# Graph network layers with attention over edges sorted by node

A Trainium2 kernel in raw Bass, and a series of changes to it. Each change is traced through the code, then its result is given.

The kernel lays 53125 edges out as 128 partitions by 416 indices, counts them per node with one-hot matmuls, and scatters whole records into order by one endpoint, once per endpoint. `load_edges` brings the endpoints and features into SBUF and builds `e.rec`, `e.key`, `e.lane16` and `e.tile16`; `count_edges` and `place_nodes` compute where each node's edges begin. `move_edges` walks 52 groups of 8 edge indices in double-buffered tiles: the scalar engine copies records into `rec`, the tensor and vector engines work out places, and gpsimd scatters the rows. Later stages gather node rows along the sorted edges, form running sums or attention terms by scans, and apply linear layers and norms. Each stage is one block of per-engine streams; counted semaphores order the engines and transfers inside it, and the end of the block separates the engines' work from the next stage.

## The inputs

The reference program's inputs, by name, type and shape:

~~~text
x: float32 [3125, 64]
src: int32 [53125]
dst: int32 [53125]
edge_attr_2: float32 [53125, 2]
edge_attr_32: float32 [53125, 32]
L0_gnn_W1n: float32 [64, 128]
L0_gnn_b1n: float32 [128]
L0_gnn_W1r: float32 [64, 128]
L0_gnn_Wl1: float32 [64, 128]
L0_gnn_bl1: float32 [128]
L0_gnn_W2n: float32 [128, 64]
L0_gnn_b2n: float32 [64]
L0_gnn_W2r: float32 [128, 64]
L0_gnn_Wl2: float32 [128, 64]
L0_gnn_bl2: float32 [64]
L1_gnn_k_w: float32 [4, 16, 16]
L1_gnn_q_w: float32 [4, 16, 16]
L1_gnn_v_w: float32 [4, 16, 16]
L1_gnn_wkn_w1: float32 [16, 32]
L1_gnn_wkn_b1: float32 [16]
L1_gnn_wkn_w2: float32 [16, 16]
L1_gnn_wkn_b2: float32 [16]
L1_gnn_wkl_w: float32 [16, 16]
L1_gnn_wkl_b: float32 [16]
L1_gnn_wvn_w1: float32 [16, 32]
L1_gnn_wvn_b1: float32 [16]
L1_gnn_wvn_w2: float32 [16, 16]
L1_gnn_wvn_b2: float32 [16]
L1_gnn_wvl_w: float32 [16, 16]
L1_gnn_wvl_b: float32 [16]
L1_gnn_cen_w: float32 [64, 64]
L1_gnn_cen_b: float32 [64]
L1_gnn_out_w: float32 [64, 64]
L1_gnn_out_b: float32 [64]
L2_gnn_weight: float32 [64, 64]
L2_gnn_bias: float32 [64]
L3_gnn_W_kqv: float32 [64, 192]
L3_gnn_b_kqv: float32 [192]
L3_gnn_W_edge: float32 [2, 64]
L3_gnn_b_edge: float32 [64]
L3_gnn_W_att1: float32 [96, 32]
L3_gnn_b_att1: float32 [32]
L3_gnn_W_att2: float32 [32, 1]
L3_gnn_b_att2: float32 [1]
L3_gnn_W_out: float32 [64, 64]
L3_gnn_b_out: float32 [64]
L3_gnn_bn_gamma: float32 [64]
L3_gnn_bn_beta: float32 [64]
~~~

## The kernel

This version passes the check below. Parts that the changes do not touch are left out, as marked.

~~~python
from contextlib import ExitStack
import concourse.bass as bass
from concourse import mybir
ALU = mybir.AluOpType
ACT = mybir.ActivationFunctionType
F32 = mybir.dt.float32
BF16 = mybir.dt.bfloat16
I32 = mybir.dt.int32
AX = mybir.AxisListType.X
P = 128
N, E = 3125, 53125
NT = -(-N // P)
NP = NT * P
CH = 416
EP = CH * P
HALF = EP // 2
PAD = NP - 1
D = 64
U = 8
G = CH // U
FAR = -1.0e30
LN2 = 0.6931471805599453
EPS = 1e-5
SRC, DST = 0, 1
def done(k):
    return k + 3
def freed(k):
    return k + 1
def flat(ap):
    return ap.rearrange("p a b -> p (a b)")
class Parts:
    pass
class Stage:
    def __init__(self, nc, ctx, name):
        self.nc, self.ctx, self.name, self.sems = nc, ctx, name, []
    def sb(self, name, shape, dt=F32):
        return self.ctx.enter_context(self.nc.sbuf_tensor(f"{self.name}_{name}", shape, dt))
    def ps(self, name, shape, dt=F32):
        return self.ctx.enter_context(self.nc.psum_tensor(f"{self.name}_{name}", shape, dt))
    def sem(self, name):
        self.sems.append(self.ctx.enter_context(self.nc.semaphore(f"{self.name}_{name}")))
        return self.sems[-1]
    def gather_sem(self, name):
        return self.nc.alloc_semaphore(f"{self.name}_{name}")
    def sb2(self, name, shape, dt=F32):
        return [self.sb(f"{name}{b}", shape, dt) for b in range(2)]
    def ps2(self, name, shape, dt=F32):
        return [self.ps(f"{name}{b}", shape, dt) for b in range(2)]
    def sem2(self, name):
        return [self.sem(f"{name}{b}") for b in range(2)]
    def block(self):
        self.ctx.callback(self.clear)
        return self.ctx.enter_context(self.nc.Block())
# ... lines 54 to 57 left out
class Steps:
    def __init__(self, eng, sem, at=0):
        self.eng, self.sem, self.n = eng, sem, at
    def __call__(self, ins):
        self.n += 1
        ins.then_inc(self.sem, 1)
        self.eng.wait_ge(self.sem, self.n)
def each_group(eng, body):
    with eng.Fori(0, G // 2 - 1) as i:
        for b in range(2):
            body(2 * i + b, b, i, True)
    for b in range(2):
        body(G - 2 + b, b, G // 2 - 1, b == 0)
def make_constants(nc, name, k):
    with ExitStack() as ctx:
        at = Stage(nc, ctx, name)
        col_i = at.sb("col_i", [P, P], I32)
        row_i = at.sb("row_i", [P, P], I32)
        row_f = at.sb("row_f", [P, P])
        iotas = at.sem("iotas")
        made = at.sem("made")
        block = at.block()
        @block.gpsimd
        def _(pool):
            nc.gpsimd.iota(col_i[:], pattern=[[1, P]], base=0, channel_multiplier=0).then_inc(iotas, 1)
            nc.gpsimd.iota(row_i[:], pattern=[[0, P]], base=0, channel_multiplier=1).then_inc(iotas, 1)
        @block.vector
        def _(dve):
            step = Steps(dve, made)
            dve.wait_ge(iotas, 2)
            step(nc.vector.tensor_copy(k.count[:], col_i[:]))
            step(nc.vector.tensor_copy(row_f[:], row_i[:]))
            step(nc.vector.tensor_scalar(k.spare[:], k.count[:, 0:NT], float(P), float(EP), ALU.mult, ALU.add))
            step(nc.vector.tensor_tensor(k.spare[:], k.spare[:], row_f[:, 0:NT], ALU.add))
            step(nc.vector.memset(k.zeros[:], 0.0))
            step(nc.vector.tensor_tensor(k.before[:], row_f[:], k.count[:], ALU.is_lt))
            step(nc.vector.tensor_tensor(k.upto[:], row_f[:], k.count[:], ALU.is_le))
            step(nc.vector.tensor_tensor(k.ident[:], row_f[:], k.count[:], ALU.is_equal))
            step(nc.vector.memset(k.ones[:], 1.0))
            step(nc.vector.tensor_copy(k.ones16[:], k.ones[:]))
            step(nc.vector.tensor_copy(k.ident16[:], k.ident[:]))
            step(nc.vector.tensor_copy(k.lanes16[:], k.count[:]))
            step(nc.vector.tensor_scalar(k.tiles16[:], k.count[:, 0:NT], float(P), None, ALU.mult))
            step(nc.vector.tensor_scalar(k.later16[:], k.before[:], -1.0, -2.0 ** 14, ALU.add, ALU.mult))
def load_edges(nc, name, src, dst, attr, column, width, e):
    per, left = E // P, E % P
    assert per + 1 == CH
    with ExitStack() as ctx:
        at = Stage(nc, ctx, name)
        ends = at.sb("ends", [P, 2, CH], I32)
        feat = at.sb("feat", [P, CH, width - 2])
        lane, tile = at.sb("lane", [P, CH], I32), at.sb("tile", [P, CH], I32)
        loaded, padded, packed, split = at.sem("loaded"), at.sem("padded"), at.sem("packed"), at.sem("split")
        block = at.block()
        a = attr.rearrange("e f -> (e f)")
        f = width - 2
        @block.vector
        def _(dve):
            nc.vector.memset(ends[:, :, per:CH], PAD).then_inc(padded, 1)
            nc.vector.memset(feat[:, per:CH, :], 0.0).then_inc(padded, 1)
            dve.wait_ge(loaded, 16 * 6)
            key = ends[:, column, :]
            nc.vector.tensor_scalar(lane[:], key, P - 1, None, ALU.bitwise_and).then_inc(split, 1)
            nc.vector.tensor_scalar(tile[:], key, 7, None, ALU.logical_shift_right).then_inc(split, 1)
            nc.vector.tensor_copy(e.key[:], key)
            for c in (SRC, DST):
                nc.vector.tensor_copy(e.rec[:, :, c], ends[:, c, :])
            dve.wait_ge(split, 2)
            nc.vector.tensor_copy(e.lane16[:], lane[:])
            nc.vector.tensor_scalar(e.tile16[:], tile[:], float(P), None, ALU.mult)
        @block.scalar
        def _(act):
            act.wait_ge(loaded, 16 * 6)
            nc.scalar.copy(e.rec[:, :, 2:width].bitcast(F32), feat[:])
        @block.sync
        def _(sp):
            sp.wait_ge(padded, 2)
            for c, ap in ((SRC, src), (DST, dst)):
                sp.dma_start(ends[:, c, 0:per], ap[0:per * P].rearrange("(p j) -> p j", p=P)).then_inc(loaded, 16)
                sp.dma_start(ends[0:left, c, per:CH], ap[per * P:E].rearrange("(p j) -> p j", j=1)).then_inc(loaded, 16)
            sp.dma_start(feat[:, 0:per, :], a[0:per * P * f].rearrange("(p j f) -> p j f", p=P, f=f)).then_inc(loaded, 16)
            sp.dma_start(feat[0:left, per:CH, :], a[per * P * f:E * f].rearrange("(p j f) -> p j f", p=left, f=f)).then_inc(loaded, 16)
class Counting:
    def __init__(self, at, nc, k, e, r):
        self.nc, self.k, self.e, self.r = nc, k, e, r
        self.lanes, self.tiles = at.sb2("counted_lanes", [P, U, P], BF16), at.sb2("counted_tiles", [P, U, NT], BF16)
        self.count_ps = at.ps("count_ps", [P, 512])
        self.tiles_hot, self.hot, self.counted = at.sem("counted_tiles_hot"), at.sem("counted_hot"), at.sem("counted")
    def dve_start(self, dve):
        dve.sem_inc(self.hot, 2)
    def dve(self, dve, g, b):
        nc, k, e = self.nc, self.k, self.e
        dve.wait_ge(self.counted, freed(g))
        nc.vector.tensor_tensor(self.tiles[b][:], e.tile16[:, bass.ds(g * U, U)].unsqueeze(2).to_broadcast([P, U, NT]),
                                k.tiles16[:].unsqueeze(1).to_broadcast([P, U, NT]), ALU.is_equal).then_inc(self.tiles_hot, 1)
        nc.vector.tensor_tensor(self.lanes[b][:], e.lane16[:, bass.ds(g * U, U)].unsqueeze(2).to_broadcast([P, U, P]),
                                k.lanes16[:].unsqueeze(1).to_broadcast([P, U, P]), ALU.is_equal).then_inc(self.hot, 1)
    def dve_end(self, dve):
        dve.wait_ge(self.counted, done(G - 1))
        self.nc.vector.tensor_copy(self.r.count[:], self.count_ps[:, 0:NT])
    def pe_start(self, pe):
        pe.sem_inc(self.counted, 2)
        self.nc.tensor.matmul(self.count_ps[:, 0:NT], self.k.ones[:], self.k.zeros[:, 0:NT], start=True, stop=True, skip_group_check=True)
    def pe(self, pe, g, b):
        pe.wait_ge(self.tiles_hot, g + 1)
        pe.wait_ge(self.hot, done(g))
        for u in range(U):
            last = self.nc.tensor.matmul(self.count_ps[:, 0:NT], self.lanes[b][:, u, :], self.tiles[b][:, u, :], start=False, stop=True, skip_group_check=True)
        last.then_inc(self.counted, 1)
def count_edges(nc, name, k, e, r, sync_beside, scalar_beside):
    with ExitStack() as ctx:
        at = Stage(nc, ctx, name)
        counting = Counting(at, nc, k, e, r)
        block = at.block()
        @block.sync
        def _(sp):
            sync_beside(sp)
        @block.scalar
        def _(act):
            scalar_beside(act)
        @block.vector
        def _(dve):
            counting.dve_start(dve)
            with dve.Fori(0, G // 2) as i:
                for b in range(2):
                    counting.dve(dve, 2 * i + b, b)
            counting.dve_end(dve)
        @block.tensor
        def _(pe):
            counting.pe_start(pe)
            with pe.Fori(0, G // 2) as i:
                for b in range(2):
                    counting.pe(pe, 2 * i + b, b)
def place_nodes(nc, name, k, r):
    with ExitStack() as ctx:
# ... lines 193 to 198 left out
        def _(dve):
            step = Steps(dve, stepped)
            dve.wait_ge(summed, 2)
            step(nc.vector.tensor_tensor_scan(tile_upto[:], sums_ps[:, 0:NT], k.zeros[:, 0:NT], 0.0, ALU.add, ALU.add))
            step(nc.vector.tensor_tensor(ends[:], tile_upto[:], sums_ps[:, 0:NT], ALU.subtract))
            step(nc.vector.tensor_tensor(ends[:], ends[:], ends_ps[:, 0:NT], ALU.add))
            step(nc.vector.tensor_tensor(starts[:], ends[:], r.count[:], ALU.subtract))
            step(nc.vector.tensor_copy(r.place[:], starts[:]))
            step(nc.vector.tensor_scalar(r.some[:], r.count[:], 1.0, None, ALU.min))
            step(nc.vector.tensor_tensor(tile_upto[:], starts[:], k.spare[:], ALU.subtract))
            step(nc.vector.tensor_tensor(tile_upto[:], tile_upto[:], r.some[:], ALU.mult))
            step(nc.vector.tensor_tensor(r.first[:], tile_upto[:], k.spare[:], ALU.add))
            step(nc.vector.tensor_scalar(r.last[:], ends[:], -1.0, 0.0, ALU.add, ALU.max))
            step(nc.vector.tensor_scalar(starts[:], starts[:], float(HALF), None, ALU.is_lt))
            step(nc.vector.tensor_scalar(ends[:], ends[:], float(HALF), None, ALU.is_gt))
            step(nc.vector.tensor_tensor(r.crosses[:], starts[:], ends[:], ALU.mult))
        @block.tensor
        def _(pe):
            nc.tensor.matmul(ends_ps[:, 0:NT], k.upto[:], r.count[:], start=True, stop=True).then_inc(summed, 1)
            nc.tensor.matmul(sums_ps[:, 0:NT], k.ones[:], r.count[:], start=True, stop=True).then_inc(summed, 1)
def move_edges(nc, name, k, e, width, r, out, other=None):
    T = NT
    with ExitStack() as ctx:
        at = Stage(nc, ctx, name)
        rec = at.sb2("rec", [P, U, width], I32)
        digits = at.sb2("digits", [P, 2, U], BF16)
        lanes, tiles = at.sb2("lanes", [P, U, P], BF16), at.sb2("tiles", [P, U, T], BF16)
        turned = at.sb2("turned", [P, U, P], BF16)
        base, base_high, base_rest = at.sb("base", [P, U, T]), at.sb2("base_high", [P, U, T], BF16), at.sb2("base_rest", [P, U, T], BF16)
        same, picked = at.sb2("same", [P, U, P], BF16), at.sb("picked", [P, U, T])
        place = at.sb2("place", [P, U], I32)
        gate = at.sb("gate", [P, 2])
        before_ps, look_ps = at.ps2("before_ps", [P, 512]), at.ps2("look_ps", [P, 512])
        turn_ps, key_ps = at.ps("turn_ps", [P, U, P], BF16), at.ps("key_ps", [P, U, P])
        moved = [at.gather_sem(f"moved{b}") for b in range(2)]
        tiles_hot, hot, held, grouped, turned_in = at.sem("tiles_hot"), at.sem("hot"), at.sem("held"), at.sem("grouped"), at.sem("turned_in")
        based, advanced, compared, looked, picks, placed = (
            at.sem("based"), at.sem("advanced"), at.sem("compared"), at.sem("looked"), at.sem("picks"), at.sem("placed"))
        gated, sent, rec_in, lanes_turned, rounded = at.sem("gated"), at.sem("sent"), at.sem("rec_in"), at.sem("lanes_turned"), at.sem("rounded")
        counting = Counting(at, nc, k, other.e, other.r) if other else None
        block = at.block()
        before = lambda b: before_ps[b][:, 0:U * T].rearrange("p (u t) -> p u t", u=U)
        look = lambda b: look_ps[b][:, 0:U * T].rearrange("p (u t) -> p u t", u=U)
        @block.sync
        def _(sp):
            sp.sem_inc(sent, 2)
            with sp.Fori(0, G // 2) as i:
                for b in range(2):
                    sp.wait_ge(moved[b], 16 * U * (i + 1))
                    sp.sem_inc(sent, 1)
        @block.scalar
        def _(act):
            def hold_digits(g, b):
                nc.scalar.copy(digits[b][:, 0, :], e.lane16[:, bass.ds(g * U, U)]).then_inc(held, 1)
                nc.scalar.copy(digits[b][:, 1, :], e.tile16[:, bass.ds(g * U, U)]).then_inc(held, 1)
            act.sem_inc(turned_in, 2)
            hold_digits(0, 0)
            def body(g, b, i, more):
                act.wait_ge(looked, freed(g))
                act.wait_ge(lanes_turned, g + 1)
                nc.scalar.copy(turned[b][:], turn_ps[:]).then_inc(turned_in, 1)
                if more:
                    act.wait_ge(grouped, done(g - 1))
                    hold_digits(g + 1, 1 - b)
                act.wait_ge(sent, freed(g))
                nc.scalar.copy(rec[b][:].bitcast(F32), e.rec[:, bass.ds(g * U, U), :].bitcast(F32)).then_inc(rec_in, 1)
            each_group(act, body)
        @block.tensor
        def _(pe):
            def group(g, b):
                pe.wait_ge(advanced, freed(g))
                pe.wait_ge(tiles_hot, g + 1)
                pe.wait_ge(hot, done(g))
                pe.wait_ge(turned_in, done(g - 1))
                for u in range(U):
                    last = nc.tensor.transpose(turn_ps[:, u, :], lanes[b][:, u, :], k.ident16[:])
                last.then_inc(lanes_turned, 1)
                for u in range(1, U):
                    for earlier in range(u):
                        nc.tensor.matmul(before(b)[:, u, :], lanes[b][:, earlier, :], tiles[b][:, earlier, :], start=(earlier == 0), stop=(earlier == u - 1))
                for u in range(U):
                    nc.tensor.matmul(before(b)[:, 0, :], lanes[b][:, u, :], tiles[b][:, u, :], start=(u == 0), stop=(u == U - 1))
                pe.wait_ge(compared, done(g - 1))
                pe.wait_ge(held, 2 * g + 2)
                for h in range(2):
                    nc.tensor.matmul(flat(key_ps[:, 4 * h:4 * h + 4, :]), k.ident16[:], k.later16[:].unsqueeze(1).to_broadcast([P, 4, P]),
                                     start=True, stop=True, skip_group_check=True)
# ... lines 286 to 351 left out
        def _(pool):
            nc.gpsimd.memset(gate[:], 0.0).then_inc(gated, 1)
            with pool.Fori(0, G // 2) as i:
                for b in range(2):
                    g = 2 * i + b
                    pool.wait_ge(gated, g + 1)
                    pool.wait_ge(rec_in, g + 1)
                    pool.wait_ge(placed, done(g))
                    nc.gpsimd.tensor_tensor(gate[:, 0:1], gate[:, 1:2], gate[:, 1:2], ALU.add).then_inc(gated, 1)
                    for u in range(U):
                        nc.gpsimd.indirect_dma_start(out=out, out_offset=bass.IndirectOffsetOnAxis(ap=place[b][:, u:u + 1], axis=0),
                                                     in_=rec[b][:, u, :], in_offset=None).then_inc(moved[b], 16)
def mark_segments(nc, name, record, column, width, keep_row, far_row):
    with ExitStack() as ctx:
        at = Stage(nc, ctx, name)
        here, keep, far = at.sb("here", [P, CH, width], I32), at.sb("keep", [P, CH]), at.sb("far", [P, CH])
        prior = at.sb("prior", [P, 2], I32)
        loaded, cleared, marked, fars, stored = at.sem("loaded"), at.sem("cleared"), at.sem("marked"), at.sem("fars"), at.sem("stored")
        block = at.block()
        @block.sync
        def _(sp):
            sp.dma_start(here[:], record.rearrange("(p j) w -> p j w", p=P)).then_inc(loaded, 16)
            sp.wait_ge(cleared, 1)
            sp.dma_start(prior[1:P, :], record.rearrange("(p j) w -> p j w", p=P)[0:P - 1, CH - 1, 0:2]).then_inc(loaded, 16)
            sp.wait_ge(fars, 1)
            sp.dma_start(keep_row.rearrange("(p j) -> p j", p=P), keep[:]).then_inc(stored, 16)
            sp.dma_start(far_row.rearrange("(p j) -> p j", p=P), far[:]).then_inc(stored, 16)
            sp.wait_ge(stored, 32)
        @block.vector
        def _(dve):
            nc.vector.memset(prior[:], -1).then_inc(cleared, 1)
            dve.wait_ge(loaded, 32)
            nc.vector.tensor_tensor(keep[:, 1:CH], here[:, 1:CH, column], here[:, 0:CH - 1, column], ALU.is_equal).then_inc(marked, 1)
            nc.vector.tensor_tensor(keep[:, 0:1], here[:, 0:1, column], prior[:, column:column + 1], ALU.is_equal).then_inc(marked, 1)
            dve.wait_ge(marked, 2)
            nc.vector.tensor_scalar(far[:], keep[:], -1.0, -FAR, ALU.add, ALU.mult).then_inc(fars, 1)
def order_edges(nc, k, names, src, dst, attrs, columns, widths, known, outs, sync_beside, scalar_beside):
    with ExitStack() as ctx:
        edges = []
        for name, attr, column, width, r in zip(names, attrs, columns, widths, known):
            at = Stage(nc, ctx, name)
            e = Parts()
            e.rec, e.key = at.sb("all_rec", [P, CH, width], I32), at.sb("all_key", [P, CH])
            e.lane16, e.tile16 = at.sb("all_lane", [P, CH], BF16), at.sb("all_tile", [P, CH], BF16)
            load_edges(nc, f"{name}_load", src, dst, attr, column, width, e)
            other = Parts()
            other.e, other.r = e, r
            edges.append(other)
        count_edges(nc, f"{names[0]}_count", k, edges[0].e, known[0], sync_beside, scalar_beside)
        for o, other in ((0, edges[1]), (1, None)):
            place_nodes(nc, f"{names[o]}_place", k, known[o])
            move_edges(nc, f"{names[o]}_move", k, edges[o].e, widths[o], known[o], outs[o], other)
    for o in range(2):
        mark_segments(nc, f"{names[o]}_mark", outs[o], columns[o], widths[o], known[o].keep, known[o].far)
def sum_over_edges(nc, name, k, record, ends, table, keep_row, running):
    Q = U // 2
    with ExitStack() as ctx:
        at = Stage(nc, ctx, name)
        rec = at.sb2("rec", [P, 2, Q, 2], I32)
        keep = at.sb2("keep", [P, Q * P])
        rows = at.sb2("rows", [P, Q, 2, D])
        run = at.sb2("run", [P, Q * P])
        back = at.sb2("back", [P, Q, 2, D])
        gate = at.sb("gate", [P, 2])
        rows_ps, back_ps = at.ps2("rows_ps", [P, Q, P]), at.ps2("back_ps", [P, Q, P])
        rec_in, keep_in, gathered, stored = at.sem2("rec_in"), at.sem2("keep_in"), [at.gather_sem(f"gathered{b}") for b in range(2)], at.sem("stored")
        turned, scanned, returned, copied, sent = at.sem("turned"), at.sem("scanned"), at.sem("returned"), at.sem("copied"), at.sem("sent")
        cleared, gated = at.sem("cleared"), at.sem("gated")
        block = at.block()
        records = record.rearrange("(s c p) w -> s p c w", s=2, p=P)
        runs = running.rearrange("(s c p) f -> s p c f", s=2, p=P)
        def load_records(sp, g, b):
            for s in range(2):
                sp.dma_start(rec[b][:, s, :, :], records[s][:, bass.ds(g * Q, Q), 0:2]).then_inc(rec_in[b], 16)
        def load_keep(sp, g, b):
            for s in range(2):
                row = keep_row[s * HALF:(s + 1) * HALF].rearrange("(o e) -> o e", o=1)[:, bass.ds(g * Q * P, Q * P)]
                sp.dma_start(keep[b][s * D:(s + 1) * D, :], row.to_broadcast([D, Q * P])).then_inc(keep_in[b], 16)
        def store(sp, g, b):
# ... lines 431 to 436 left out
        def _(sp):
            sp.sem_inc(sent, 2)
            for b in range(2):
                load_records(sp, b, b)
                load_keep(sp, b, b)
            with sp.Fori(0, G // 2 - 1) as i:
                for b in range(2):
                    g = 2 * i + b
                    sp.wait_ge(gathered[b], 16 * U * (i + 1))
                    load_records(sp, g + 2, b)
                    sp.wait_ge(scanned, done(g))
                    load_keep(sp, g + 2, b)
                    store(sp, g, b)
            for b in range(2):
                store(sp, G - 2 + b, b)
        @block.gpsimd
        def _(pool):
            nc.gpsimd.memset(gate[:], 0.0).then_inc(gated, 1)
            with pool.Fori(0, G // 2) as i:
                for b in range(2):
                    g = 2 * i + b
                    pool.wait_ge(gated, g + 1)
                    pool.wait_ge(turned, freed(g))
                    pool.wait_ge(rec_in[b], 32 * (i + 1))
                    nc.gpsimd.tensor_tensor(gate[:, 0:1], gate[:, 1:2], gate[:, 1:2], ALU.add).then_inc(gated, 1)
                    for u in range(Q):
                        for s in range(2):
                            nc.gpsimd.indirect_dma_start(out=rows[b][:, u, s, :], out_offset=None, in_=table,
                                                         in_offset=bass.IndirectOffsetOnAxis(ap=rec[b][:, s, u, ends:ends + 1], axis=0)).then_inc(gathered[b], 16)
        @block.tensor
        def _(pe):
            pe.sem_inc(turned, 2)
            pe.sem_inc(returned, 2)
            with pe.Fori(0, G // 2) as i:
                for b in range(2):
                    g = 2 * i + b
                    pe.wait_ge(scanned, freed(g))
                    pe.wait_ge(gathered[b], 16 * U * (i + 1))
                    for u in range(Q):
                        last = nc.tensor.transpose(rows_ps[b][:, u, :], flat(rows[b][:, u, :, :]), k.ident[:])
                    last.then_inc(turned, 1)
                    pe.wait_ge(copied, freed(g))
                    pe.wait_ge(scanned, done(g))
                    for u in range(Q):
                        last = nc.tensor.transpose(back_ps[b][:, u, :], run[b][:, u * P:(u + 1) * P], k.ident[:])
                    last.then_inc(returned, 1)
        @block.vector
        def _(dve):
            nc.vector.memset(run[1][:], 0.0).then_inc(cleared, 1)
            dve.wait_ge(cleared, 1)
            dve.sem_inc(scanned, 2)
            with dve.Fori(0, G // 2) as i:
                for b in range(2):
                    g = 2 * i + b
                    dve.wait_ge(keep_in[b], 32 * (i + 1))
                    dve.wait_ge(returned, freed(g))
                    dve.wait_ge(scanned, done(g - 1))
                    dve.wait_ge(turned, done(g))
                    nc.vector.tensor_tensor_scan(run[b][:], keep[b][:], flat(rows_ps[b][:]), run[1 - b][:, Q * P - 1:Q * P],
                                                 ALU.mult, ALU.add).then_inc(scanned, 1)
        @block.scalar
        def _(act):
            act.sem_inc(copied, 2)
            with act.Fori(0, G // 2) as i:
                for b in range(2):
                    g = 2 * i + b
                    act.wait_ge(sent, freed(g))
                    act.wait_ge(returned, done(g))
                    nc.scalar.copy(back[b][:].rearrange("p a s f -> p (a s f)"), flat(back_ps[b][:])).then_inc(copied, 1)
def rows_at_last_edges(nc, name, running, last_edge, out):
    with ExitStack() as ctx:
        at = Stage(nc, ctx, name)
        gathered = at.gather_sem("gathered")
        block = at.block()
        @block.gpsimd
        def _(pool):
            for t in range(NT):
                nc.gpsimd.indirect_dma_start(out=out[:, t, :], out_offset=None, in_=running,
                                             in_offset=bass.IndirectOffsetOnAxis(ap=last_edge[:, t:t + 1], axis=0)).then_inc(gathered, 16)
            pool.wait_ge(gathered, 16 * NT)
def rows_to_first_edges(nc, name, rows, first_edge, cleared, clears, starts):
    with ExitStack() as ctx:
        at = Stage(nc, ctx, name)
        scattered = at.gather_sem("scattered")
        block = at.block()
        @block.gpsimd
        def _(pool):
            pool.wait_ge(cleared, clears)
            for t in range(NT):
                nc.gpsimd.indirect_dma_start(out=starts, out_offset=bass.IndirectOffsetOnAxis(ap=first_edge[:, t:t + 1], axis=0),
                                             in_=rows[:, t, :], in_offset=None).then_inc(scattered, 16)
            pool.wait_ge(scattered, 16 * NT)
def node_sums(nc, name, running, last_edge, has_edges, crosses, scale, out):
    with ExitStack() as ctx:
        at = Stage(nc, ctx, name)
        sums, middle, part = at.sb("sums", [P, NT, D]), at.sb("middle", [P, D]), at.sb("part", [P, NT, D])
        rows_at_last_edges(nc, f"{name}_ends", running, last_edge, sums)
        loaded, stepped = at.sem("loaded"), at.sem("stepped")
        block = at.block()
        wide = lambda col: col[:].unsqueeze(2).to_broadcast([P, NT, D])
        @block.sync
        def _(sp):
            sp.dma_start(middle[:], running[HALF - 1:HALF, :].to_broadcast([P, D])).then_inc(loaded, 16)
        @block.vector
        def _(dve):
            step = Steps(dve, stepped)
            dve.wait_ge(loaded, 16)
            step(nc.vector.tensor_tensor(part[:], middle[:].unsqueeze(1).to_broadcast([P, NT, D]), wide(crosses), ALU.mult))
            step(nc.vector.tensor_tensor(sums[:], sums[:], part[:], ALU.add))
            step(nc.vector.tensor_tensor(sums[:], sums[:], wide(has_edges), ALU.mult))
            step(nc.vector.tensor_tensor(out, sums[:], wide(scale), ALU.mult))
# ... lines 548 to 555 left out
        def _(dve):
            step = Steps(dve, stepped)
            step(nc.vector.reciprocal(part[:], sums[:, :, 0:D]))
            step(nc.vector.tensor_tensor(part[:], part[:], has_edges[:].unsqueeze(2).to_broadcast([P, NT, D]), ALU.mult))
            step(nc.vector.tensor_tensor(out, sums[:, :, D:2 * D], part[:], ALU.mult))
def linear(nc, name, k, rows, weights, width, bias, out):
    B = 5
    with ExitStack() as ctx:
# ... lines 564 to 569 left out
        def _(pe):
            pe.sem_inc(turned, 1)
            pe.sem_inc(multiplied, 1)
            with pe.Fori(0, NT // B) as j:
                pe.wait_ge(copied, j + 1)
                pe.wait_ge(in_hand, j + 1)
                for t in range(B):
                    last = nc.tensor.transpose(turn_ps[:, t, :], held[:, t, :], k.ident[:])
                last.then_inc(turned, 1)
                pe.wait_ge(added, j + 1)
                pe.wait_ge(copied, j + 2)
                for t in range(B):
                    last = nc.tensor.matmul(out_ps[:, t, 0:width], turned_rows[:, t, :], weights[:, 0:width], start=True, stop=True)
                last.then_inc(multiplied, 1)
        @block.scalar
        def _(act):
            act.sem_inc(copied, 1)
            with act.Fori(0, NT // B) as j:
                act.wait_ge(turned, j + 1)
                nc.scalar.copy(held[:], rows[:, bass.ds(B * j, B), :]).then_inc(in_hand, 1)
                act.wait_ge(multiplied, j + 1)
                act.wait_ge(turned, j + 2)
                nc.scalar.copy(flat(turned_rows[:]), flat(turn_ps[:, 0:B, :])).then_inc(copied, 1)
        @block.vector
        def _(dve):
            dve.sem_inc(added, 1)
            with dve.Fori(0, NT // B) as j:
                dve.wait_ge(multiplied, j + 2)
                nc.vector.tensor_tensor(out[:, bass.ds(B * j, B), 0:width], out_ps[:, 0:B, 0:width],
                                        bias[:, 0:width].unsqueeze(1).to_broadcast([P, B, width]), ALU.add).then_inc(added, 1)
def layer_norm(nc, step, root, x, out, centred, squares, stat):
    v = nc.vector
    wide = lambda: stat[:].unsqueeze(2).to_broadcast([P, NT, D])
    step(v.tensor_reduce(stat[:], x, AX, ALU.add))
    step(v.tensor_scalar(stat[:], stat[:], 1.0 / D, None, ALU.mult))
    step(v.tensor_tensor(centred[:], x, wide(), ALU.subtract))
    step(v.tensor_tensor(squares[:], centred[:], centred[:], ALU.mult))
# ... lines 607 to 610 left out
    step(v.tensor_tensor(centred[:], centred[:], wide(), ALU.mult))
    step(v.tensor_scalar(out, centred[:], 0.0, None, ALU.max))
def attention_pass(nc, name, k, record, width, far_end, table, starts, near_width, keep_row, far_row, running, front):
    L, Q = U * P, U // 2
    M = Q * P
    W = near_width
    with ExitStack() as ctx:
        at = Stage(nc, ctx, name)
        w = Parts()
        w.at, w.nc, w.k, w.Q, w.M = at, nc, k, Q, M
        w.rec = at.sb2("rec", [P, U, width], I32)
        w.far_rows = at.sb2("far_rows", [P, U, P])
        near_rows = at.sb2("near_rows", [P, U, D + 4])
# ... lines 624 to 650 left out
        def _(sp):
            def load(g, b):
                sp.dma_start(w.rec[b][:], records[:, bass.ds(g * U, U), :]).then_inc(w.rec_in[b], 16)
            def load_near(g, b):
                sp.dma_start(near_rows[b][:, :, 0:W], firsts[:, bass.ds(g * U, U), :]).then_inc(near_in[b], 16)
# ... lines 656 to 693 left out
        def _(pool):
            nc.gpsimd.memset(gate[:], 0.0).then_inc(gated, 1)
            with pool.Fori(0, G // 2) as i:
                for b in range(2):
                    g = 2 * i + b
                    pool.wait_ge(gated, g + 1)
                    pool.wait_ge(w.rows_turned, 2 * g + 2)
                    pool.wait_ge(w.rec_in[b], 16 * (i + 1))
                    nc.gpsimd.tensor_tensor(gate[:, 0:1], gate[:, 1:2], gate[:, 1:2], ALU.add).then_inc(gated, 1)
                    for u in range(U):
                        nc.gpsimd.indirect_dma_start(out=w.far_rows[b][:, u, :], out_offset=None, in_=table,
                                                     in_offset=bass.IndirectOffsetOnAxis(ap=w.rec[b][:, u, far_end:far_end + 1], axis=0)).then_inc(w.gathered[b], 16)
        @block.tensor
        def _(pe):
# ... lines 708 to 817 left out
        def _(act):
# ... lines 819 to 830 left out
            def copy_back(g, b, i, h):
                act.wait_ge(stored[1 - b], 16 * (i + 1))
                act.wait_ge(returned, 2 * g + h + 3)
                nc.scalar.copy(flat(back[1 - b][:, h * Q:(h + 1) * Q, :]), flat(back_ps[:])).then_inc(copied, 1)
            def body(g, b, i, more):
                if not isinstance(g, int):
# ... lines 837 to 858 left out
class FilterFront:
    F = 32
    terms = D + 4
    sums_first = True
    def __init__(self, weights):
        self.c = weights
# ... lines 865 to 882 left out
    def act_records(self, w, act, g, b, i):
        nc = w.nc
        act.wait_ge(self.features_turned, done(g - 1))
        act.wait_ge(w.rec_in[b], 16 * (i + 1))
        nc.scalar.copy(self.packed[:], w.rec[b][:, :, 2:2 + self.F].bitcast(F32)).then_inc(w.rec_used, 1)
    def act_features(self, w, act, g):
        nc = w.nc
        act.wait_ge(self.hidden, done(g - 1))
        act.wait_ge(self.features_turned, done(g))
        nc.scalar.copy(self.features[:], self.features_ps[:, 0, :]).then_inc(self.features_in, 1)
    def act_hidden(self, w, act, g, b):
        nc = w.nc
# ... lines 895 to 922 left out
    def pe_hidden(self, w, pe, g):
        nc = w.nc
        pe.wait_ge(self.features_in, done(g))
        nc.tensor.matmul(self.features_ps[:, 1, :], self.c.hidden[:], self.features[:], start=True, stop=True).then_inc(self.hidden, 1)
    def pe_filters(self, w, pe, g):
# ... lines 928 to 961 left out
class MixFront:
    F = 2
    terms = D + 1
    sums_first = False
    def __init__(self, weights):
        self.c = weights
# ... lines 968 to 983 left out
    def act_records(self, w, act, g, b, i):
        nc = w.nc
        act.wait_ge(self.features_turned, done(g - 1))
        act.wait_ge(w.rec_in[b], 16 * (i + 1))
        nc.scalar.copy(self.features[:], w.rec[b][:, :, 2:4].bitcast(F32)).then_inc(w.rec_used, 1)
    def act_features(self, w, act, g):
        nc = w.nc
        act.wait_ge(self.edged, done(g - 1))
        act.wait_ge(self.features_turned, done(g))
        nc.scalar.copy(self.turned_features[:], self.features_ps[0:U * self.F, 0:P]).then_inc(self.features_in, 1)
    def act_hidden(self, w, act, g, b):
        pass
    def act_filters(self, w, act, g, b):
        nc = w.nc
        act.wait_ge(w.rows_turned, 2 * g + 2)
        act.wait_ge(self.edged, done(g))
        nc.scalar.activation(flat(self.edge[b][:]), flat(self.edge_ps[:]), ACT.Relu, bias=self.c.edge_bias[:]).then_inc(self.rectified, 1)
    def act_values(self, w, act, g, b):
        nc = w.nc
        act.wait_ge(w.weighted, freed(g))
        for h in range(2):
            act.wait_ge(w.rows_turned, 2 * g + h + 5)
            nc.scalar.copy(w.values[b][D:P, h * w.M:(h + 1) * w.M], flat(w.rows_ps[h][D:P, :, :])).then_inc(self.values_in, 1)
    def act_terms(self, w, act, g):
        nc = w.nc
# ... lines 1009 to 1019 left out
    def pe_features(self, w, pe, g, b, i):
        nc, k = w.nc, w.k
        pe.wait_ge(self.features_in, done(g - 1))
        pe.wait_ge(w.rec_used, done(g))
        nc.tensor.transpose(self.features_ps[0:U * self.F, 0:P], flat(self.features[:]), k.ident[:]).then_inc(self.features_turned, 1)
        pe.wait_ge(self.rectified, done(g - 1))
        pe.wait_ge(self.features_in, done(g))
        for u in range(U // 2):
            last = nc.tensor.matmul(self.edge_ps[:, u, :], self.c.edge[:, u, :], self.turned_features[:], start=True, stop=True)
# ... lines 1029 to 1138 left out
        def _(dve):
            for z in zeroed:
                nc.vector.memset(z[:], 0.0)
            nc.vector.memset(c.filter.half[:], 0.5)
    p.moves = moves
    return p
def finish_weights(nc, name, k, p):
# ... lines 1146 to 1149 left out
    with ExitStack() as ctx:
# ... lines 1151 to 1155 left out
        def _(pe):
            pe.wait_ge(p.loaded, loads)
            nc.tensor.matmul(query_ps[:, 0:D + 4], query[:], key[:], start=True, stop=True).then_inc(multiplied, 1)
        @block.vector
        def _(dve):
            step = Steps(dve, stepped)
            dve.wait_ge(p.loaded, loads)
            step(nc.vector.tensor_tensor(c.sage1[D:P, :], c.sage1[D:P, :], more1[D:P, :], ALU.add))
            step(nc.vector.tensor_tensor(c.sage2[:, D:P], c.sage2[:, D:P], more2[:], ALU.add))
            step(nc.vector.tensor_tensor(c.sage1_bias[:], c.sage1_bias[:], more_bias1[:], ALU.add))
            step(nc.vector.tensor_tensor(c.sage2_bias[:, D:P], c.sage2_bias[:, D:P], more_bias2[:], ALU.add))
            step(nc.vector.tensor_scalar(c.mix3[D:P, :], c.mix3[D:P, :], 32.0 ** -0.5, None, ALU.mult))
            step(nc.vector.tensor_scalar(negative[:], out_weight[:], -1.0, None, ALU.mult))
            step(nc.vector.tensor_tensor(c.mix.out_size[:], out_weight[:], negative[:], ALU.max))
            step(nc.vector.tensor_tensor(negative[0:D, :], negative[0:D, :], out_weight[0:D, :], ALU.is_lt))
            step(nc.vector.tensor_scalar(out_weight[0:D, :], negative[0:D, :], 2.0, -1.0, ALU.mult, ALU.add))
            step(nc.vector.tensor_scalar(c.mix.sums[:], c.mix.sums[:], out_weight[:], None, ALU.mult))
            dve.wait_ge(multiplied, 1)
            step(nc.vector.tensor_copy(c.tables1[:, P:P + D + 4], query_ps[:, 0:D + 4]))
# ... lines 1175 to 1182 left out
        def _(dve):
            step = Steps(dve, stepped)
            given = [0]
            def root():
                given[0] += 1
                dve.sem_inc(squared, 1)
                dve.wait_ge(rooted, given[0])
            norm = lambda x, out: layer_norm(nc, step, root, x, out, centred, squares, stat)
            o = Parts()
            o.v, o.step, o.root, o.norm, o.tmp, o.stat = nc.vector, step, root, norm, centred, stat
            program(o)
            dve.sem_inc(finished, 1)
        @block.scalar
        def _(act):
            for r in range(roots):
                act.wait_ge(squared, r + 1)
                nc.scalar.sqrt(stat[:], stat[:]).then_inc(rooted, 1)
        @block.sync
        def _(sp):
            sp.wait_ge(finished, 1)
            for out, in_ in stores:
                sp.dma_start(out, in_).then_inc(stored, 16)
            if stores:
                sp.wait_ge(stored, 16 * len(stores))
# ... lines 1207 to 1213 left out
        def _(act):
            step = Steps(act, sized)
            step(nc.scalar.activation(size[:], x, ACT.Abs))
            step(nc.scalar.activation(size[:], size[:], ACT.Exp, scale=-1.0))
            nc.scalar.activation(size[:], size[:], ACT.Ln, scale=0.5, bias=k.weights.filter.half[:]).then_inc(logged, 1)
        @block.vector
        def _(dve):
            dve.wait_ge(logged, 1)
            nc.vector.scalar_tensor_tensor(out, x, 0.0, size[:], ALU.max, ALU.add).then_inc(stepped, 1)
ZEROS = 4 * CH
def build(nc, a, out):
    dram = lambda name, shape, dt=F32: nc.dram_tensor(name, shape, dt, kind="Internal").ap()
    by_tile = lambda table: table.rearrange("(t p) f -> p t f", p=P)
    with ExitStack() as ctx:
# ... lines 1228 to 1238 left out
        starts_cleared = nc.alloc_semaphore("starts_cleared")
        def move_weights(sp):
            with nc.allow_non_contiguous_dma(reason="small biases turned into columns"):
                for out, in_ in weights.moves:
                    sp.dma_start(out, in_).then_inc(weights.loaded, 16)
        def clear_starts(act):
            for starts in (starts1, starts3):
# ... lines 1246 to 1267 left out
        with ExitStack() as first:
# ... lines 1269 to 1273 left out
            def _(dve):
                nc.vector.memset(x[:, whole:NT, :], 0.0).then_inc(cleared, 1)
            @block.sync
            def _(sp):
                sp.dma_start(x[:, 0:whole, :], by_tile(a["x"][0:whole * P, :])).then_inc(loaded, 16)
                sp.wait_ge(cleared, 1)
                sp.dma_start(x[0:N - whole * P, whole, :], a["x"][whole * P:N, :]).then_inc(loaded, 16)
                sp.wait_ge(loaded, 32)
        def start0(o):
            v, step, tmp = o.v, o.step, o.tmp
# ... lines 1284 to 1359 left out
_NAMES = {
# ... lines 1361 to 1374 left out
def kernel(**inputs):
# ... lines 1376 to 1380 left out
    for short, name in _NAMES.items():
# ... lines 1382 to 1388 left out
        args[short] = nc.dram_tensor(f"in_{short}", v.shape, mybir.dt.from_np(v.dtype), kind="ExternalInput").ap()
    head = lambda count: (np.arange(D) * count // D)[:, None] == (np.arange(P) % D * count // D)[None, :]
    per_head = np.arange(4)[:, None] == (np.arange(P) % D * 4 // D)[None, :]
    for short, v in (("same_head4", np.concatenate([head(4), per_head])), ("same_head2", np.concatenate([head(2), np.ones((1, P), bool)]))):
        arrays[f"in_{short}"] = v.astype(np.float32)
        args[short] = nc.dram_tensor(f"in_{short}", v.shape, F32, kind="ExternalInput").ap()
    out = nc.dram_tensor("out_x", (N, D), F32, kind="ExternalOutput").ap()
# ... lines 1396 to 1398 left out
~~~

## The check

Each version is built for the chip and then run in the instruction-level simulator with its race detector on. The run must end, and the outputs must be finite and agree with the reference within bounds. A version can fail by a data race (a PSUM bank conflict among them), a semaphore race, a deadlock, NaN or inf, wrong values, a read of memory that it has not written, or a refusal by the build. The simulator fills memory that was never written with NaN and refuses most reads of bytes that still belong to an earlier tile.

## Change 1, to the kernel above

~~~diff
--- before.py
+++ after.py
@@ -99,23 +99,23 @@
             step(nc.vector.tensor_copy(k.lanes16[:], k.count[:]))
             step(nc.vector.tensor_scalar(k.tiles16[:], k.count[:, 0:NT], float(P), None, ALU.mult))
             step(nc.vector.tensor_scalar(k.later16[:], k.before[:], -1.0, -2.0 ** 14, ALU.add, ALU.mult))
-def load_edges(nc, name, src, dst, attr, column, width, e):
+def load_edges(nc, name, src, dst, column, width, e):
     per, left = E // P, E % P
     assert per + 1 == CH
     with ExitStack() as ctx:
         at = Stage(nc, ctx, name)
         ends = at.sb("ends", [P, 2, CH], I32)
-        feat = at.sb("feat", [P, CH, width - 2])
         lane, tile = at.sb("lane", [P, CH], I32), at.sb("tile", [P, CH], I32)
         loaded, padded, packed, split = at.sem("loaded"), at.sem("padded"), at.sem("packed"), at.sem("split")
         block = at.block()
-        a = attr.rearrange("e f -> (e f)")
-        f = width - 2
         @block.vector
         def _(dve):
             nc.vector.memset(ends[:, :, per:CH], PAD).then_inc(padded, 1)
-            nc.vector.memset(feat[:, per:CH, :], 0.0).then_inc(padded, 1)
-            dve.wait_ge(loaded, 16 * 6)
+            if e.narrow:
+                nc.vector.memset(e.narrow[:, per:CH, :], 0.0)
+            else:
+                nc.vector.memset(e.rec[:, per:CH, 2:width], 0)
+            dve.wait_ge(loaded, 16 * 4)
             key = ends[:, column, :]
             nc.vector.tensor_scalar(lane[:], key, P - 1, None, ALU.bitwise_and).then_inc(split, 1)
             nc.vector.tensor_scalar(tile[:], key, 7, None, ALU.logical_shift_right).then_inc(split, 1)
@@ -125,18 +125,18 @@
             dve.wait_ge(split, 2)
             nc.vector.tensor_copy(e.lane16[:], lane[:])
             nc.vector.tensor_scalar(e.tile16[:], tile[:], float(P), None, ALU.mult)
-        @block.scalar
-        def _(act):
-            act.wait_ge(loaded, 16 * 6)
-            nc.scalar.copy(e.rec[:, :, 2:width].bitcast(F32), feat[:])
         @block.sync
         def _(sp):
-            sp.wait_ge(padded, 2)
+            sp.wait_ge(padded, 1)
             for c, ap in ((SRC, src), (DST, dst)):
                 sp.dma_start(ends[:, c, 0:per], ap[0:per * P].rearrange("(p j) -> p j", p=P)).then_inc(loaded, 16)
                 sp.dma_start(ends[0:left, c, per:CH], ap[per * P:E].rearrange("(p j) -> p j", j=1)).then_inc(loaded, 16)
-            sp.dma_start(feat[:, 0:per, :], a[0:per * P * f].rearrange("(p j f) -> p j f", p=P, f=f)).then_inc(loaded, 16)
-            sp.dma_start(feat[0:left, per:CH, :], a[per * P * f:E * f].rearrange("(p j f) -> p j f", p=left, f=f)).then_inc(loaded, 16)
+def load_features(eng, attr, width, e):
+    per, left, f = E // P, E % P, width - 2
+    a = attr.rearrange("e f -> (e f)")
+    rec = e.narrow[:] if e.narrow else e.rec[:, :, 2:width].bitcast(F32)
+    eng.dma_start(rec[:, 0:per, :], a[0:per * P * f].rearrange("(p j f) -> p j f", p=P, f=f)).then_inc(e.features_in, 16)
+    eng.dma_start(rec[0:left, per:CH, :], a[per * P * f:E * f].rearrange("(p j f) -> p j f", p=left, f=f)).then_inc(e.features_in, 16)
 class Counting:
     def __init__(self, at, nc, k, e, r):
         self.nc, self.k, self.e, self.r = nc, k, e, r
@@ -252,6 +252,7 @@
                 nc.scalar.copy(digits[b][:, 0, :], e.lane16[:, bass.ds(g * U, U)]).then_inc(held, 1)
                 nc.scalar.copy(digits[b][:, 1, :], e.tile16[:, bass.ds(g * U, U)]).then_inc(held, 1)
             act.sem_inc(turned_in, 2)
+            act.wait_ge(e.features_in, 32)
             hold_digits(0, 0)
             def body(g, b, i, more):
                 act.wait_ge(looked, freed(g))
@@ -393,7 +394,9 @@
             e = Parts()
             e.rec, e.key = at.sb("all_rec", [P, CH, width], I32), at.sb("all_key", [P, CH])
             e.lane16, e.tile16 = at.sb("all_lane", [P, CH], BF16), at.sb("all_tile", [P, CH], BF16)
-            load_edges(nc, f"{name}_load", src, dst, attr, column, width, e)
+            e.features_in = at.gather_sem("features_in")
+            e.narrow = at.sb("narrow", [P, CH, width - 2]) if width < 16 else None
+            load_edges(nc, f"{name}_load", src, dst, column, width, e)
             other = Parts()
             other.e, other.r = e, r
             edges.append(other)
~~~

The change takes the feature transfers and the scalar copy out of load_edges, defines load_features with an optional e.narrow buffer, and adds a wait on e.features_in in move_edges. Two things are to be checked: whether e.rec[:, :, 2:width] holds every edge's features before move_edges copies it into rec, and whether e.features_in reaches the 32 awaited ahead of hold_digits(0, 0).

`load_edges` writes `e.rec[:, :, c]` for `SRC` and `DST` and zeroes one feature index, 415. The feature transfers now sit in `load_features`, a name that the diff introduces and that none of its lines calls. Indices 0 to 414 of `e.rec[:, :, 2:width]` stay unwritten. The copy of `e.rec` into `rec` would read them, but it stands in `body`, behind the new wait, so this fault is not reached.

`e.features_in` is a new name too. Its only increments are the two `.then_inc(e.features_in, 16)` in the uncalled function, so it stays at 0. In `move_edges` the scalar engine adds 2 to `turned_in` and parks at `act.wait_ge(e.features_in, 32)`.

`hold_digits(0, 0)` comes after it, so `held` stays 0 and the tensor engine cannot pass `pe.wait_ge(held, 2 * g + 2)`, which needs 2. `rec_in` stays 0, so gpsimd cannot pass `pool.wait_ge(rec_in, g + 1)` and scatters nothing; the sync engine waits for 128 on `moved[0]`. None of them raises `e.features_in`: a deadlock.

Verdict: it deadlocks.

Result: the version deadlocked.

~~~text
DeadlockException: Deadlock detected!
simulate(): machine quiescent with 42 timeline(s) still parked — deadlock:
  core 0 I-1150: parked on SemWait { wait: SyncWait { sync_type: semaphore, id: 124, ant_name: Some("sort_dst_move_grouped"), wait_mode: sem_ge_reg, wait_value: None, wait_reg: Some("DVE_tmp_1146") }, receive_overhead_ns: 11 }
  core 0 I-1314: parked on SemWait { wait: SyncWait { sync_type: semaphore, id: 134, ant_name: Some("sort_dst_move_rec_in"), wait_mode: sem_ge_reg, wait_value: None, wait_reg: Some("Pool_tmp_1309") }, receive_overhead_ns: 8 }
  core 0 I-581: parked on SemWait { wait: SyncWait { sync_type: semaphore, id: 119, ant_name: Some("sort_dst_move_moved0"), wait_mode: sem_ge_reg, wait_value: None, wait_reg: Some("SP_tmp_578") }, receive_overhead_ns: 0 }
[cut]
~~~

## Change 2, to the kernel above

~~~diff
--- before.py
+++ after.py
@@ -99,23 +99,23 @@
             step(nc.vector.tensor_copy(k.lanes16[:], k.count[:]))
             step(nc.vector.tensor_scalar(k.tiles16[:], k.count[:, 0:NT], float(P), None, ALU.mult))
             step(nc.vector.tensor_scalar(k.later16[:], k.before[:], -1.0, -2.0 ** 14, ALU.add, ALU.mult))
-def load_edges(nc, name, src, dst, attr, column, width, e):
+def load_edges(nc, name, src, dst, column, width, e):
     per, left = E // P, E % P
     assert per + 1 == CH
     with ExitStack() as ctx:
         at = Stage(nc, ctx, name)
         ends = at.sb("ends", [P, 2, CH], I32)
-        feat = at.sb("feat", [P, CH, width - 2])
         lane, tile = at.sb("lane", [P, CH], I32), at.sb("tile", [P, CH], I32)
         loaded, padded, packed, split = at.sem("loaded"), at.sem("padded"), at.sem("packed"), at.sem("split")
         block = at.block()
-        a = attr.rearrange("e f -> (e f)")
-        f = width - 2
         @block.vector
         def _(dve):
             nc.vector.memset(ends[:, :, per:CH], PAD).then_inc(padded, 1)
-            nc.vector.memset(feat[:, per:CH, :], 0.0).then_inc(padded, 1)
-            dve.wait_ge(loaded, 16 * 6)
+            if e.narrow:
+                nc.vector.memset(e.narrow[:, per:CH, :], 0.0)
+            else:
+                nc.vector.memset(e.rec[:, per:CH, 2:width], 0)
+            dve.wait_ge(loaded, 16 * 4)
             key = ends[:, column, :]
             nc.vector.tensor_scalar(lane[:], key, P - 1, None, ALU.bitwise_and).then_inc(split, 1)
             nc.vector.tensor_scalar(tile[:], key, 7, None, ALU.logical_shift_right).then_inc(split, 1)
@@ -125,18 +125,18 @@
             dve.wait_ge(split, 2)
             nc.vector.tensor_copy(e.lane16[:], lane[:])
             nc.vector.tensor_scalar(e.tile16[:], tile[:], float(P), None, ALU.mult)
-        @block.scalar
-        def _(act):
-            act.wait_ge(loaded, 16 * 6)
-            nc.scalar.copy(e.rec[:, :, 2:width].bitcast(F32), feat[:])
         @block.sync
         def _(sp):
-            sp.wait_ge(padded, 2)
+            sp.wait_ge(padded, 1)
             for c, ap in ((SRC, src), (DST, dst)):
                 sp.dma_start(ends[:, c, 0:per], ap[0:per * P].rearrange("(p j) -> p j", p=P)).then_inc(loaded, 16)
                 sp.dma_start(ends[0:left, c, per:CH], ap[per * P:E].rearrange("(p j) -> p j", j=1)).then_inc(loaded, 16)
-            sp.dma_start(feat[:, 0:per, :], a[0:per * P * f].rearrange("(p j f) -> p j f", p=P, f=f)).then_inc(loaded, 16)
-            sp.dma_start(feat[0:left, per:CH, :], a[per * P * f:E * f].rearrange("(p j f) -> p j f", p=left, f=f)).then_inc(loaded, 16)
+def load_features(eng, attr, width, e):
+    per, left, f = E // P, E % P, width - 2
+    a = attr.rearrange("e f -> (e f)")
+    rec = e.narrow[:] if e.narrow else e.rec[:, :, 2:width].bitcast(F32)
+    eng.dma_start(rec[:, 0:per, :], a[0:per * P * f].rearrange("(p j f) -> p j f", p=P, f=f)).then_inc(e.features_in, 16)
+    eng.dma_start(rec[0:left, per:CH, :], a[per * P * f:E * f].rearrange("(p j f) -> p j f", p=left, f=f)).then_inc(e.features_in, 16)
 class Counting:
     def __init__(self, at, nc, k, e, r):
         self.nc, self.k, self.e, self.r = nc, k, e, r
@@ -393,11 +393,23 @@
             e = Parts()
             e.rec, e.key = at.sb("all_rec", [P, CH, width], I32), at.sb("all_key", [P, CH])
             e.lane16, e.tile16 = at.sb("all_lane", [P, CH], BF16), at.sb("all_tile", [P, CH], BF16)
-            load_edges(nc, f"{name}_load", src, dst, attr, column, width, e)
+            e.features_in = at.gather_sem("features_in")
+            e.narrow = at.sb("narrow", [P, CH, width - 2]) if width < 16 else None
+            load_edges(nc, f"{name}_load", src, dst, column, width, e)
             other = Parts()
             other.e, other.r = e, r
             edges.append(other)
-        count_edges(nc, f"{names[0]}_count", k, edges[0].e, known[0], sync_beside, scalar_beside)
+        def transfers(sp):
+            load_features(sp, attrs[0], widths[0], edges[0].e)
+            sync_beside(sp)
+            load_features(sp, attrs[1], widths[1], edges[1].e)
+        def copies(act):
+            scalar_beside(act)
+            for edge, width in zip(edges, widths):
+                if edge.e.narrow:
+                    act.wait_ge(edge.e.features_in, 32)
+                    nc.scalar.copy(edge.e.rec[:, :, 2:width].bitcast(F32), edge.e.narrow[:])
+        count_edges(nc, f"{names[0]}_count", k, edges[0].e, known[0], transfers, copies)
         for o, other in ((0, edges[1]), (1, None)):
             place_nodes(nc, f"{names[o]}_place", k, known[o])
             move_edges(nc, f"{names[o]}_move", k, edges[o].e, widths[o], known[o], outs[o], other)
~~~

The change moves the feature transfers from load_edges to load_features, issued beside count_edges either straight into e.rec or into e.narrow, which copies then moves into e.rec. Two things are to be checked: whether the padding memsets finish before the load_features transfers write the same column, and whether transfers straight into e.rec have landed before move_edges reads e.rec.

In `load_edges` the vector engine zeroes index 415 of `e.narrow` or of the feature columns of `e.rec`, without an increment. The sync engine issues `load_features` in the block of `count_edges`, after the block of `load_edges` has ended. The same boundary orders `nc.vector.tensor_copy(e.rec[:, :, c], ends[:, c, :])` before the scalar engine's read in `move_edges`. The memsets therefore precede the transfers.

`FilterFront` reads 32 features per record, so its `width` is at least 34, `e.narrow` is `None`, and both transfers write `e.rec` directly. The only wait on `e.features_in`, a name new in this diff, stands in `copies` under `if edge.e.narrow:`, which skips these records. The block's end does not stand in for it: the Trainium skill's page "DMA: Bandwidth & Descriptors" says that a transfer's data has landed only when the full increment has arrived.

In `move_edges` the scalar engine's copy from `e.rec` into `rec[b]` is gated by `looked`, `lanes_turned`, `grouped` and `sent`. Nothing orders it after the write of `rec[:, 0:per, :]`, which is a data race.

Verdict: it fails with a data race.

Result: the version failed with a data race.

~~~text
RaceCondition: Single-core race (core 0)
READ(sort_src_all_rec) without proper synchronization with prior op WRITE(sort_src_all_rec) that updates sort_src_features_in to 16, but this READ only waited on sort_src_features_in >= 0. The prior op is SDMA packets on HWDGE queue of SP (qSPDynamicHW) engines 0,1,2,3,4,5,6,7,8,9,10,11,12,13,14,15 (#117 on engine 0).
Prior Instruction I-364 :  SP DMACopy out=[dt.float32@sort_src_all_rec_set+2:[[14144, 128], [34, 415], [1, 32]]] in=[dt.float32@in_edge_attr_32_set:[[320, 5312], [1, 1], [1, 320]]] queue=qSPDynamicHW mode=Copy oob_is_err=True cce_op=AluOpType.bypass single_packet=False ant_dge_precooked=False  update:S[sort_src_features_in]+=16
[cut]
~~~

## Change 3, to the kernel above

~~~diff
--- before.py
+++ after.py
@@ -99,23 +99,23 @@
             step(nc.vector.tensor_copy(k.lanes16[:], k.count[:]))
             step(nc.vector.tensor_scalar(k.tiles16[:], k.count[:, 0:NT], float(P), None, ALU.mult))
             step(nc.vector.tensor_scalar(k.later16[:], k.before[:], -1.0, -2.0 ** 14, ALU.add, ALU.mult))
-def load_edges(nc, name, src, dst, attr, column, width, e):
+def load_edges(nc, name, src, dst, column, width, e):
     per, left = E // P, E % P
     assert per + 1 == CH
     with ExitStack() as ctx:
         at = Stage(nc, ctx, name)
         ends = at.sb("ends", [P, 2, CH], I32)
-        feat = at.sb("feat", [P, CH, width - 2])
         lane, tile = at.sb("lane", [P, CH], I32), at.sb("tile", [P, CH], I32)
         loaded, padded, packed, split = at.sem("loaded"), at.sem("padded"), at.sem("packed"), at.sem("split")
         block = at.block()
-        a = attr.rearrange("e f -> (e f)")
-        f = width - 2
         @block.vector
         def _(dve):
             nc.vector.memset(ends[:, :, per:CH], PAD).then_inc(padded, 1)
-            nc.vector.memset(feat[:, per:CH, :], 0.0).then_inc(padded, 1)
-            dve.wait_ge(loaded, 16 * 6)
+            if e.narrow:
+                nc.vector.memset(e.narrow[:, per:CH, :], 0.0)
+            else:
+                nc.vector.memset(e.rec[:, per:CH, 2:width], 0)
+            dve.wait_ge(loaded, 16 * 4)
             key = ends[:, column, :]
             nc.vector.tensor_scalar(lane[:], key, P - 1, None, ALU.bitwise_and).then_inc(split, 1)
             nc.vector.tensor_scalar(tile[:], key, 7, None, ALU.logical_shift_right).then_inc(split, 1)
@@ -125,18 +125,18 @@
             dve.wait_ge(split, 2)
             nc.vector.tensor_copy(e.lane16[:], lane[:])
             nc.vector.tensor_scalar(e.tile16[:], tile[:], float(P), None, ALU.mult)
-        @block.scalar
-        def _(act):
-            act.wait_ge(loaded, 16 * 6)
-            nc.scalar.copy(e.rec[:, :, 2:width].bitcast(F32), feat[:])
         @block.sync
         def _(sp):
-            sp.wait_ge(padded, 2)
+            sp.wait_ge(padded, 1)
             for c, ap in ((SRC, src), (DST, dst)):
                 sp.dma_start(ends[:, c, 0:per], ap[0:per * P].rearrange("(p j) -> p j", p=P)).then_inc(loaded, 16)
                 sp.dma_start(ends[0:left, c, per:CH], ap[per * P:E].rearrange("(p j) -> p j", j=1)).then_inc(loaded, 16)
-            sp.dma_start(feat[:, 0:per, :], a[0:per * P * f].rearrange("(p j f) -> p j f", p=P, f=f)).then_inc(loaded, 16)
-            sp.dma_start(feat[0:left, per:CH, :], a[per * P * f:E * f].rearrange("(p j f) -> p j f", p=left, f=f)).then_inc(loaded, 16)
+def load_features(eng, attr, width, e):
+    per, left, f = E // P, E % P, width - 2
+    a = attr.rearrange("e f -> (e f)")
+    rec = e.narrow[:] if e.narrow else e.rec[:, :, 2:width].bitcast(F32)
+    eng.dma_start(rec[:, 0:per, :], a[0:per * P * f].rearrange("(p j f) -> p j f", p=P, f=f)).then_inc(e.features_in, 16)
+    eng.dma_start(rec[0:left, per:CH, :], a[per * P * f:E * f].rearrange("(p j f) -> p j f", p=left, f=f)).then_inc(e.features_in, 16)
 class Counting:
     def __init__(self, at, nc, k, e, r):
         self.nc, self.k, self.e, self.r = nc, k, e, r
@@ -252,6 +252,7 @@
                 nc.scalar.copy(digits[b][:, 0, :], e.lane16[:, bass.ds(g * U, U)]).then_inc(held, 1)
                 nc.scalar.copy(digits[b][:, 1, :], e.tile16[:, bass.ds(g * U, U)]).then_inc(held, 1)
             act.sem_inc(turned_in, 2)
+            act.wait_ge(e.features_in, 32)
             hold_digits(0, 0)
             def body(g, b, i, more):
                 act.wait_ge(looked, freed(g))
@@ -393,11 +394,23 @@
             e = Parts()
             e.rec, e.key = at.sb("all_rec", [P, CH, width], I32), at.sb("all_key", [P, CH])
             e.lane16, e.tile16 = at.sb("all_lane", [P, CH], BF16), at.sb("all_tile", [P, CH], BF16)
-            load_edges(nc, f"{name}_load", src, dst, attr, column, width, e)
+            e.features_in = at.gather_sem("features_in")
+            e.narrow = at.sb("narrow", [P, CH, width - 2]) if width < 16 else None
+            load_edges(nc, f"{name}_load", src, dst, column, width, e)
             other = Parts()
             other.e, other.r = e, r
             edges.append(other)
-        count_edges(nc, f"{names[0]}_count", k, edges[0].e, known[0], sync_beside, scalar_beside)
+        def transfers(sp):
+            load_features(sp, attrs[0], widths[0], edges[0].e)
+            sync_beside(sp)
+            load_features(sp, attrs[1], widths[1], edges[1].e)
+        def copies(act):
+            scalar_beside(act)
+            for edge, width in zip(edges, widths):
+                if edge.e.narrow:
+                    act.wait_ge(edge.e.features_in, 32)
+                    nc.scalar.copy(edge.e.rec[:, :, 2:width].bitcast(F32), edge.e.narrow[:])
+        count_edges(nc, f"{names[0]}_count", k, edges[0].e, known[0], transfers, copies)
         for o, other in ((0, edges[1]), (1, None)):
             place_nodes(nc, f"{names[o]}_place", k, known[o])
             move_edges(nc, f"{names[o]}_move", k, edges[o].e, widths[o], known[o], outs[o], other)
~~~

The change issues the feature transfers through load_features beside count_edges, passes narrow features through e.narrow, and makes move_edges wait on e.features_in before hold_digits(0, 0). Two things are to be checked: whether features on both routes are in e.rec before move_edges copies it into rec, and whether the padding memsets finish before load_features writes the same column.

`load_features` issues two transfers per edge set, 16 each on `e.features_in`, so 32 is reached only when both have landed in full, as the Trainium skill's page "DMA: Bandwidth & Descriptors" states for a completion count. With `e.narrow`, the scalar engine awaits 32 in `copies` and then fills `e.rec[:, :, 2:width]`; the end of that block separates this copy from `move_edges`.

Without `e.narrow`, the transfers write `e.rec` directly. `act.wait_ge(e.features_in, 32)` stands ahead of `hold_digits(0, 0)` and `body` on the scalar engine, which is also the engine that copies `e.rec` into `rec[b]`. Every such read follows both landings. The semaphore's `Stage` in `order_edges` never calls `block()`, so no clear is registered and 32 persists.

The memsets write index 415 on 128 partitions in the block of `load_edges`; the transfers are issued in the later block of `count_edges`. The first transfer fills indices 0 to 414, the second index 415 on partitions 0 to 4, and partitions 5 to 127 keep their zeros. Every element is written, in order.

Verdict: it passes the check.

Result: the version passed the check.

## Change 4, to the kernel above

~~~diff
--- before.py
+++ after.py
@@ -125,13 +125,9 @@
             dve.wait_ge(split, 2)
             nc.vector.tensor_copy(e.lane16[:], lane[:])
             nc.vector.tensor_scalar(e.tile16[:], tile[:], float(P), None, ALU.mult)
-        @block.scalar
-        def _(act):
-            act.wait_ge(loaded, 16 * 6)
-            nc.scalar.copy(e.rec[:, :, 2:width].bitcast(F32), feat[:])
         @block.sync
         def _(sp):
-            sp.wait_ge(padded, 2)
+            sp.wait_ge(padded, 1)
             for c, ap in ((SRC, src), (DST, dst)):
                 sp.dma_start(ends[:, c, 0:per], ap[0:per * P].rearrange("(p j) -> p j", p=P)).then_inc(loaded, 16)
                 sp.dma_start(ends[0:left, c, per:CH], ap[per * P:E].rearrange("(p j) -> p j", j=1)).then_inc(loaded, 16)
~~~

The change removes the scalar engine's copy of feat into e.rec from load_edges and lowers the sync engine's wait on padded from 2 to 1. Two things are to be checked: whether the memset of feat[:, per:CH, :] is complete before the transfer into feat[0:left, per:CH, :] starts, and whether e.rec[:, :, 2:width] is written before move_edges reads it.

The vector engine issues two memsets that each add 1 to `padded`: first `ends[:, :, per:CH]`, then `feat[:, per:CH, :]`. Its queue is strict FIFO, as the Trainium skill's page "PSUM — Partial Sum Buffer" states, so a count of 1 speaks for the memset of `ends` alone. After `sp.wait_ge(padded, 1)` the sync engine meets no further wait and issues all six transfers. The sixth writes `feat[0:left, per:CH, :]`, which is index 415 on partitions 0 to 4, inside the region of the second memset. No count that the sync engine awaited covers that memset, so two writes to the same bytes of `feat` are unordered: a data race.

`load_edges` without the scalar copy writes only columns 0 and 1 of `e.rec`, through `nc.vector.tensor_copy(e.rec[:, :, c], ends[:, c, :])`. The features stay in `feat`, which nothing in the function reads now, so the overlapping writes alone would not harm a chip's output. The unwritten `e.rec[:, :, 2:width]` is a second, real fault, but `move_edges` reads it only in a later block. The race in `load_edges` comes first.

Verdict: it fails with a data race.

Result: the version failed with a data race.

~~~text
RaceCondition: Single-core race (core 0)
WRITE(sort_dst_load_feat) without proper synchronization with prior op WRITE(sort_dst_load_feat) which is DVE instruction #33, but this WRITE is only synchronized with DVE instructions through #32. The current op is SDMA packets on HWDGE queue of SP (qSPDynamicHW) engines 0,1,2,3,4 (#5 on engine 0).
Prior Instruction I-158 : DVE Memset out=[dt.float32@sort_dst_load_feat_set+830:[[832, 128], [1, 2]]] mode=Const constant=0  update:S[sort_dst_load_padded]++1
Current Instruction I-176 :  SP DMACopy out=[dt.float32@sort_dst_load_feat_set+830:[[832, 5], [1, 2]]] in=[dt.float32@in_edge_attr_2_set+106240:[[2, 5], [1, 2]]] queue=qSPDynamicHW mode=Copy oob_is_err=True cce_op=AluOpType.bypass single_packet=False ant_dge_precooked=True  update:S[sort_dst_load_loaded]+=16
~~~
